# A change to a kernel

A Trainium2 kernel in raw Bass for eight cores. Each change is traced through the code before it is run; then its result is given, and at the end why.

## The inputs

From the reference program:

~~~python
kernel_name = 'mk_conv_attn_hybrid_d2_conv_nchw512_59d656'
~~~

The reference program's inputs, by name, type and shape, before any split over the cores:

~~~text
x: float32 [8, 512, 32, 32]
L0_conv_gn_w: float32 [512]
L0_conv_gn_b: float32 [512]
L0_conv_w_qkv: float32 [1536, 512]
L0_conv_b_qkv: float32 [1536]
L0_conv_w_proj: float32 [512, 512]
L0_conv_b_proj: float32 [512]
L1_attn_W_qkv: float32 [1536, 512]
L1_attn_b_qkv: float32 [1536]
L1_attn_W_out: float32 [512, 512]
L1_attn_b_out: float32 [512]
L1_ffn_qidx: int32 [512, 512]
L1_ffn_scales: float32 [4096]
L1_ffn_W: float32 [512, 512]
~~~

## The kernel

This version passes the check below. Parts that the changes do not touch are left out, as marked.

~~~python
from contextlib import ExitStack
import concourse.bass as bass
import numpy as np
from concourse import mybir
F32 = mybir.dt.float32
F32R = mybir.dt.float32r
I32 = mybir.dt.int32
ALU = mybir.AluOpType
ACT = mybir.ActivationFunctionType
AX_X = mybir.AxisListType.X
CORES = 8
P = 128
C, L = 512, 1024
CH = C // P
HEADS = 8
HD = C // HEADS
PAIRS = HEADS // 2
HALF = 512
SC = L // P
UNITS = PAIRS * SC
GROUPS = 32
GN_EPS = 1e-5
LN_EPS = 1e-5
NF4_BLOCK = 64
HI, LO = 0, 1
ALL_PASSES = (0, 1, 2)
SPLITS = ((HI, HI), (LO, HI), (HI, LO))
Q_SCALE = HD ** -0.5
NF4 = (-1.0, -0.6961928009986877, -0.5250730514526367, -0.39491748809814453, -0.28444138169288635,
       -0.18477343022823334, -0.09105003625154495, 0.0, 0.07958029955625534, 0.16093020141124725,
       0.24611230194568634, 0.33791524171829224, 0.44070982933044434, 0.5626170039176941,
       0.7229568362236023, 1.0)
QK_ORDER = [("K", 0, 0), ("Q", 0, 0), ("Q", 0, 1), ("K", 0, 1)]
QK_ORDER += [(kind, pair, half) for pair in range(1, PAIRS) for half in range(2) for kind in ("Q", "K")]
FIRST, SECOND, WHOLE = (0, 1), (2, 3), (0, 1, 2, 3)
PROLOGUE = QK_ORDER[:4] + [("V", 0)]
FILL = {
# ... lines 38 to 50 left out
W_MEAN_AT = (25, 26)
for _half, _k in enumerate(W_MEAN_AT):
    FILL[_k] = [(("W", _half), WHOLE)]
FILL_USERS = [(t, n % 4) for n, t in enumerate(PROLOGUE)]
_full = len(PROLOGUE)
for _k in sorted(FILL):
# ... lines 57 to 59 left out
        elif 0 in _chunks:
            FILL_USERS.append((_t, _full % 2))
            _full += 1
FILL_BANK = dict(FILL_USERS)
def fill_bank_user_before(tile):
    n = [t for t, _ in FILL_USERS].index(tile)
    earlier = [t for t, bank in FILL_USERS[:n] if bank == FILL_BANK[tile]]
    return earlier[-1] if earlier else None
def finished(k, place):
    return [t for t, chunks in FILL.get(k, [])[place:place + 1] if CH - 1 in chunks]
NF4_COUNTS = dict(enumerate((4, 2, 2, 3, 3, 2, 2, 2, 3, 3, 3, 3, 3, 2, 2, 2, 3, 2, 3, 3, 3, 2, 1, 1, 2, 2, 1), start=5))
NF4_STEPS, _done = {}, 0
for _k, _count in NF4_COUNTS.items():
    NF4_STEPS[_k] = range(_done, _done + _count)
    _done += _count
assert _done == len(NF4) * CH
NF4_ADDS = (len(NF4) - 1) * CH
W_SUM = {11: [(0, 1)], 13: [(0, 2)], 15: [(0, 3)], 17: [(1, 1)], 19: [(1, 2)], 21: [(1, 3)]}
W_CENTRE = {26: [(0, 0), (0, 1)], 27: [(0, 2), (0, 3)], 28: [(1, 0), (1, 1)], 29: [(1, 2), (1, 3)]}
W_HI = {29: (0,), 30: (1,), 31: (2, 3)}
EARLY_H = {29: 0, 30: 1}
WP_LO = {4 + c: c for c in range(CH)}
MAIN = ([("H", j) for j in range(8)] + [("K", n) for n in range(SC)] + [("V", n) for n in range(SC)]
        + [("WF", 0), ("WF", 1)] + [("M", p) for p in range(PAIRS)] + [("WF", 2), ("WF", 3)]
        + [("A", c) for c in range(CH)] + [("O", j) for j in range(8)] + [("Y", j) for j in range(8)])
MAIN_BANK = {t: n % 4 for n, t in enumerate(MAIN)}
LAST_PARTS = (slice(0, HALF // 2), slice(HALF // 2, HALF))
WARM_UP = 5
def program(nc, x, w_qk, w_v, w_proj, b_v0, vectors0, group_mean,
            w_kv, w_q, w_out, w_ffn, qidx, scales, b_k1, b_v1, vectors1, consts, out):
    with ExitStack() as ctx:
        def sem(name):
            return ctx.enter_context(nc.semaphore(name))
        KB = 1024
        base = -(-nc.sbuf_base // 32) * 32
        room = nc.sbuf_usable_end - base
        def place(name, at, shape, dt=F32):
            size = int(np.prod(shape[1:])) * 4
            assert at * KB + size <= room, (name, at * KB + size, room)
            return nc.alloc_sbuf_tensor_at(name, shape, dt, offset=base + int(at * KB))
# ... lines 100 to 112 left out
        nf4_q = place("nf4_q", 64, [P, CH, C], I32)
        nf4_w = place("nf4_w", 72, [P, CH, C])
# ... lines 115 to 130 left out
        raw_p = place("raw_p", 160, [P, CH, C])
        raw_qk = place("raw_qk", 176, [P, PAIRS, CH, 2 * P])
        a_sb = place("a_sb", 160, [P, 2, CH, L], F32R)
        a_whole = place("a_whole", 176, [P, CH, L])
        wffn = place("wffn", 160, [P, 2, CH, C], F32R)
        wlora = place("wlora", 176, [P, 2, CH, C], F32R)
        t2_split = place("t2_split", 160, [P, 2, CH, L], F32R)
        vs = place("vs", 192, [P, 2, 2 * HD])
        ones = place("ones", 192, [P, P], F32R)
        nf4_pick = place("nf4_pick", 193, [P, 4, C])
        bk_rows = place("bk_rows", 193, [P, C])
        bv1_rows = place("bv1_rows", 195, [P, C])
        ctx_sb = place("ctx_sb", 197, [P, PAIRS, P])
        k_max_run = place("k_max_run", 199, [P, C])
        bv0_rows = place("bv0_rows", 201, [P, C])
        total = place("total", 201, [P, HALF])
        w_total = [total, place("w_total1", 188, [P, HALF])]
        totals = [total, place("total1", 197, [P, HALF])]
        ob_parts = place("ob_parts", 193, [P, C])
        gmat = place("gmat", 203, [P, P])
        cst = place("cst", 203.5, [P, 3, P])
        MEAN_OF, ONES, IDENT = range(3)
        small_at = [205.0]
        def small(name, shape):
            at = small_at[0]
            small_at[0] += -(-int(np.prod(shape[1:])) * 4 // 32) * 32 / KB
            return place(name, at, shape)
        bias0 = small("bias0", [P, 5, CH])
        BQ, BK, BP, GW, GB = range(5)
        bias1 = small("bias1", [P, 2, CH])
        BQ1, BO1 = range(2)
        bq_scaled = small("bq_scaled", [P, CH])
        neg_half = small("neg_half", [P, CH])
        nf4_scale = small("nf4_scale", [P, CH, C // NF4_BLOCK])
        neg_max, row_sum, inv_sum = (small(n, [P, 2, 2]) for n in ("neg_max", "row_sum", "inv_sum"))
        st = small("st", [P, CH, 2, 6])
        mv = small("mv", [P, CH, 2])
        (g_mean, dev, dev2, spread, g_var, g_rstd, g_scale, g_tmp, g_shift, wl_sum, wl_mean, wq_sum, wq_mean, k_max,
         k_inv, m_bias, ob) = (small(n, [P, CH]) for n in (
             "g_mean", "dev", "dev2", "spread", "g_var", "g_rstd", "g_scale", "g_tmp", "g_shift", "wl_sum", "wl_mean",
             "wq_sum", "wq_mean", "k_max", "k_inv", "m_bias", "ob"))
        var_eps = small("var_eps", [P, 4, 4])
        rstd = small("rstd", [P, 4, 4])
        vec_split = place("vec_split", small_at[0], [P, 2, 4], F32R)
        s_ps = [ctx.enter_context(nc.psum_tensor(f"scores{h}", [P, L], F32)) for h in range(2)]
        pv_ps = ctx.enter_context(nc.psum_tensor("pv_ps", [P, L], F32))
        fill_ps = [ctx.enter_context(nc.psum_tensor(f"fill{i}", [P, HALF], F32)) for i in range(2)]
# ... lines 178 to 190 left out
        nf4_q_loaded, nf4_scale_loaded, wkv_loaded, rows1_loaded = (sem(n) for n in (
            "nf4_q_loaded", "nf4_scale_loaded", "wkv_loaded", "rows1_loaded"))
# ... lines 193 to 199 left out
            "wqk_hi", "wqk_split", "wv_hi", "wv_split", "wp_hi", "wp_split"))
        ready = {k: sem(f"{k}_tile_ready") for k in ("QK", "V", "W")}
        evacuated = {k: sem(f"{k}_tile_evacuated") for k in ("QK", "V", "W")}
        qk_tile_hi = sem("qk_tile_hi")
        scores_ready, max_ready, exp_done = ([sem(f"{n}{h}") for h in range(2)] for n in (
            "scores_ready", "max_ready", "exp_done"))
        inv_ready, vs_ready, pv_done, a_raw, a_hi, a_done = (sem(n) for n in (
            "inv_ready", "vs_ready", "pv_done", "a_raw", "a_hi", "a_done"))
        a_last = sem("a_last")
        nf4_picked, nf4_added, nf4_scaled = sem("nf4_picked"), sem("nf4_added"), sem("nf4_scaled")
        w_summed, wkv_hi, wkv_split = (sem(n) for n in ("w_summed", "wkv_hi", "wkv_split"))
        made = {k: sem(f"l1_{k}_made") for k in ("H", "K", "V", "WF", "M", "A", "O", "Y")}
        left = {k: sem(f"l1_{k}_left_psum") for k in ("H", "K", "V", "WF", "M", "A", "O", "Y")}
        t_hi, t_lo, t2_ready, t2_hi, t2_lo = (sem(n) for n in ("t_hi", "t_lo", "t2_ready", "t2_hi", "t2_lo"))
        ob_parted, total_ready, mean_ready, centred, squared, sq_total_ready = (sem(n) for n in (
            "ob_parted", "total_ready", "mean_ready", "centred", "squared", "sq_total_ready"))
        var_ready, eps_added, rstd_ready, diag_ready, rows_ready, rows_copied = (sem(n) for n in (
            "var_ready", "eps_added", "rstd_ready", "diag_ready", "rows_ready", "rows_copied"))
        max_taken, max_turned, k_max_ready, k_diag_ready, k_max_rows, k_shifted, k_exp = (sem(n) for n in (
# ... lines 219 to 230 left out
        def cols(half):
            return slice(half * HALF, (half + 1) * HALF)
        def tile_count(t):
            if t[0] in "QK":
                return "QK", QK_ORDER.index(t) + 1
            return t[0], t[1] + 1
        def left_fill_bank(t):
            kind, n = tile_count(t)
            return evacuated[kind], n * (CH if kind == "W" else 1)
        block = ctx.enter_context(nc.Block())
        @block.sync
        def _(sp):
            def copy_k(pair, half):
                sp.wait_ge(evacuated["QK"], tile_count(("K", pair, half))[1])
                c = cols(half)
                sp.dma_start(kk[64:128, 0, :, c].bitcast(F32), kk[0:64, 0, :, c].bitcast(F32)).then_inc(k_copied[half], 16)
                sp.dma_start(kk[0:64, 1, :, c].bitcast(F32), kk[64:128, 1, :, c].bitcast(F32)).then_inc(k_copied[half], 16)
# ... lines 248 to 265 left out
            sp.wait_ge(ready["V"], SC)
            sp.dma_start(nf4_q[:, :, :], qidx).then_inc(nf4_q_loaded, 16)
            sp.dma_start(nf4_scale[:, :, :], scales).then_inc(nf4_scale_loaded, 16)
            copy_k(1, 0)
            copy_k(1, 1)
            sp.wait_ge(ready["QK"], 8)
            sp.dma_start(wkv_raw[:, :, :], w_kv).then_inc(wkv_loaded, 16)
            for pair in range(2, PAIRS):
                for half in range(2):
                    copy_k(pair, half)
            sp.wait_ge(ready["QK"], 16)
            for i in range(CH):
                sp.dma_start(x_res[:, i, :], x[:, i, :]).then_inc(res_loaded[i], 16)
            sp.wait_ge(nf4_added, NF4_ADDS)
            sp.dma_start(bk_rows[:, :], b_k1.partition_broadcast(P)).then_inc(rows1_loaded, 16)
            sp.dma_start(bv1_rows[:, :], b_v1.partition_broadcast(P)).then_inc(rows1_loaded, 16)
            sp.wait_ge(wkv_split, CH)
            sp.dma_start(wffn_raw[:, :, :], w_ffn).then_inc(wffn_loaded, 16)
            sp.dma_start(wq[:, :, :], w_q).then_inc(wq_loaded, 16)
            sp.wait_ge(wl_hi, 1)
            sp.wait_ge(wl_split, 1)
            sp.dma_start(wo_raw[:, :, :], w_out).then_inc(wo_loaded, 16)
            for j in range(8):
                o, half = j % CH, j // CH
                for n, part in enumerate(LAST_PARTS if j == 7 else [slice(0, HALF)]):
                    sp.wait_ge(left["Y"], j + n + 1)
                    sp.dma_start(out[:, o, cols(half)][:, part], tok[:, o, cols(half)][:, part]).then_inc(stored, 16)
            sp.wait_ge(stored, 16 * 9)
        @block.tensor
        def _(pe):
            def split_product(out_ps, stationary, moving, steps=None, before_chunk=None):
                all_steps = [(c, a, m) for c in range(CH) for a, m in SPLITS]
                chunk = None
                for k in steps or range(len(all_steps)):
                    c, a, m = all_steps[k]
                    if before_chunk and c != chunk:
                        before_chunk(c)
                    chunk = c
                    mm = pe.matmul(out_ps, stationary(a, c), moving(m, c), start=(k == 0), stop=(k == len(all_steps) - 1))
                return mm
            def steps_of(chunks, passes=ALL_PASSES):
                return [len(SPLITS) * c + n for c in chunks for n in passes]
            def fill_tile(t, chunks, passes=ALL_PASSES):
                bank = tile_ps[FILL_BANK[t]]
                if 0 in chunks and 0 in passes and (before := fill_bank_user_before(t)):
                    pe.wait_ge(*left_fill_bank(before))
                steps = steps_of(chunks, passes)
                def input_ready(c, half):
                    if t in PROLOGUE:
                        pe.wait_ge(xn_hi, CH * half + c + 1)
                        if 2 in passes:
                            pe.wait_ge(xn_lo[c % 2], 2 * half + c // 2 + 1)
# ... lines 318 to 347 left out
            def values(k):
                pair, s = k // SC, k % SC
                pe.wait_ge(vs_ready, k + 1)
                for half in range(2):
                    if k == 0:
                        pe.wait_ge(evacuated["QK"], 4)
                    elif s == 0:
                        pe.wait_ge(a_raw, 2 * (pair - 1) + half + 1)
                    for h in range(2):
                        mm = pe.matmul(pv_ps[64 * h:64 * h + 64, cols(half)], vs[:, k % 2, h * HD:(h + 1) * HD],
                                       probs[:, k % 2, h, cols(half)], start=(s == 0), stop=(s == SC - 1))
                mm.then_inc(pv_done, 1)
            def main_bank(t):
                n = MAIN.index(t)
                if n >= 4:
                    kind, j = MAIN[n - 4]
                    pe.wait_ge(left[kind], j + 1)
                return main_ps[MAIN_BANK[t]]
# ... lines 366 to 405 left out
            def mean(job):
                pe.wait_ge(total_ready, job + 1)
                if job == 0:
                    pe.wait_ge(exp_done[1], UNITS)
                elif job == 2:
                    pe.wait_ge(rows_copied, 2)
                else:
                    pe.wait_ge(centred, CH * job)
                pe.matmul(rows_ps, cst[:, MEAN_OF, :], totals[job % 2][:, :], start=True, stop=True).then_inc(mean_ready, 1)
            def variance(job):
                pe.wait_ge(sq_total_ready, job + 1)
                for n in range(4):
                    mm = pe.matmul(var_ps[:, job, n:n + 1], totals[job % 2][:, n * P:(n + 1) * P], cst[:, MEAN_OF, 0:1], start=True, stop=True)
                mm.then_inc(var_ready, 1)
            def rows_of_diagonal(out_ps):
                for part in (HI, LO):
                    mm = pe.matmul(out_ps, ones[:, :], diag[:, part, :, :].rearrange("p a n -> p (a n)"), start=(part == HI),
                                   stop=(part == LO))
                return mm
            def rstd_to_rows(job):
                pe.wait_ge(diag_ready, job + 1)
                if job == 0:
                    pe.wait_ge(centred, CH * 2)
                elif job == 1:
                    pe.wait_ge(rows_copied, job)
                if job == 0:
                    pe.wait_ge(ones_made, 1)
                rows_of_diagonal(rstd_ps[job]).then_inc(rows_ready, 1)
            def tokens_product(kind, n, chunks):
                bank = main_bank((kind, n)) if 0 in chunks else main_ps[MAIN_BANK[kind, n]]
                pe.wait_ge(t_lo, CH * (n // 4 + 1))
                if kind == "K" and n == 0:
                    pe.wait_ge(wkv_split, CH)
                at = 0 if kind == "K" else C
                mm = split_product(bank, lambda a, c: t_split[:, a, c, n * P:(n + 1) * P], lambda m, c: wkv[:, m, c, at:at + C],
                                   steps_of(chunks))
                if CH - 1 in chunks:
                    mm.then_inc(made[kind], 1)
            def context(n):
                pe.wait_ge(left["V"], n + 1)
                pe.wait_ge(k_exp, n + 1)
                for p in range(PAIRS):
                    for h in range(2):
                        d = (2 * p + h) * HD
                        mm = pe.matmul(ctx_ps[64 * h:64 * h + 64, p, :], ke[:, n, d:d + HD], v1[:, n % 4, 2 * p + h, :],
                                       start=(n == 0 and p == 0), stop=(n == SC - 1), skip_group_check=True)
                mm.then_inc(ctx_made, 1)
            def ffn_matrix(d):
                bank = main_bank(("WF", d))
                if d == 0:
                    pe.wait_ge(wl_split, 1)
                    pe.wait_ge(wffn_split, 1)
                split_product(bank, lambda a, m: wlora[:, a, m, d * P:(d + 1) * P], lambda b, m: wffn[:, b, m, :])\
                    .then_inc(made["WF"], 1)
            def context_matrix(p):
                bank = main_bank(("M", p))
                pe.wait_ge(ctx_done, 1)
                pe.wait_ge(wq_centred, CH)
                pe.matmul(bank, ctx_sb[:, p, :], wq[:, p, :], start=True, stop=True).then_inc(made["M"], 1)
            def query_bias():
                for p in range(PAIRS):
                    mm = pe.matmul(vec_ps[:, 0, p:p + 1], ctx_sb[:, p, :], bias1[:, BQ1, p:p + 1], start=True, stop=True)
                mm.then_inc(mb_made, 1)
            def output_bias():
                pe.wait_ge(ob_parted, PAIRS)
                for o in range(CH):
                    mm = pe.matmul(vec_ps[:, 1, o:o + 1], ob_parts[:, o * P:(o + 1) * P], cst[:, ONES, 0:1], start=True, stop=True)
                mm.then_inc(ob_made, 1)
            def attention_matrix(c):
                bank = main_bank(("A", c))
                if c == 0:
                    pe.wait_ge(wo_split, 1)
                split_product(bank, lambda a, p: m1[:, a, p, c * P:(c + 1) * P], lambda m, p: wo[:, m, p, :],
                              before_chunk=(lambda p: pe.wait_ge(left["M"], p + 1)) if c == 0 else None).then_inc(made["A"], 1)
            def attention_out(j, chunks):
                o, half = j % CH, j // CH
                bank = main_bank(("O", j)) if 0 in chunks else main_ps[MAIN_BANK["O", j]]
                mm = split_product(bank, lambda a, c: a_mat[:, a, c, o * P:(o + 1) * P], lambda m, c: t_split[:, m, c, cols(half)],
                                   steps_of(chunks), (lambda c: pe.wait_ge(left["A"], c + 1)) if j == 0 else None)
                if CH - 1 in chunks:
                    mm.then_inc(made["O"], 1)
# ... lines 487 to 570 left out
        def _(act):
            def split_qk_weights(pair):
                act.wait_ge(qk_loaded[pair], 16)
                for n, scale in ((0, Q_SCALE), (P, 1.0)):
                    nc.scalar.activation(wqk[pair][:, HI, :, n:n + P], raw_qk[:, pair, :, n:n + P], ACT.Copy, scale=scale)\
                        .then_inc(qk_hi, 1)
# ... lines 577 to 594 left out
            def attention_hi(pair):
                act.wait_ge(pv_done, SC * (pair + 1))
                if pair == 0:
                    act.wait_ge(wp_split, CH)
                    act.wait_ge(qk_split, 2 * PAIRS)
                if pair < PAIRS - 1:
                    for half in range(2):
                        nc.scalar.activation(a_whole[:, pair, cols(half)], pv_ps[:, cols(half)], ACT.Copy).then_inc(a_raw, 1)
                else:
                    for half in range(2):
                        nc.scalar.activation(a_sb[:, HI, pair, cols(half)], pv_ps[:, cols(half)], ACT.Copy).then_inc(a_hi, 1)
            def attention_hi_of_raw(pair):
                for half in range(2):
                    act.wait_ge(a_raw, 2 * pair + half + 1)
                    nc.scalar.activation(a_sb[:, HI, pair, cols(half)], a_whole[:, pair, cols(half)], ACT.Copy).then_inc(a_hi, 1)
# ... lines 610 to 645 left out
            def token_hi(j):
                o, half = j % CH, j // CH
                act.wait_ge(left["H"], j + 1)
                nc.scalar.activation(t_split[:, HI, o, cols(half)], tok[:, o, cols(half)], ACT.Copy).then_inc(t_hi, 1)
            def square(job):
                for c in range(CH):
                    act.wait_ge(centred, CH * job + c + 1)
                    nc.scalar.activation(centred_t[:, c, :], centred_t[:, c, :], ACT.Square).then_inc(squared, 1)
            def copy_rows(job):
                act.wait_ge(rows_ready, job + 1)
                nc.scalar.activation(rstd_rows[job // 2][:, cols(job % 2)], rstd_ps[job], ACT.Copy).then_inc(rows_copied, 1)
            def matrix_hi(kind, n, dst, signal):
                act.wait_ge(made[kind], n + 1)
                nc.scalar.activation(dst[:, HI, n, :], main_ps[MAIN_BANK[kind, n]], ACT.Copy).then_inc(signal, 1)
            def row_sums(weights, sums, summed):
                for c in range(CH):
                    nc.scalar.activation(weights[:, c, :], weights[:, c, :], ACT.Copy, accum_out=sums[:, c:c + 1]).then_inc(summed, 1)
# ... lines 663 to 674 left out
            copy_rows(0)
            act.wait_ge(nf4_scaled, 1)
            row_sums(nf4_w, wl_sum, wl_summed)
            copy_rows(1)
            act.wait_ge(wl_centred, CH)
            nc.scalar.activation(wlora[:, HI, :, :], nf4_w[:, :, :], ACT.Copy).then_inc(wl_hi, 1)
            act.wait_ge(wq_loaded, 16)
            row_sums(wq, wq_sum, wq_summed)
# ... lines 683 to 696 left out
            def token2_hi(j):
                o, half = j % CH, j // CH
                act.wait_ge(t2_ready, j + 1)
                nc.scalar.activation(t2_split[:, HI, o, cols(half)], tok[:, o, cols(half)], ACT.Copy).then_inc(t2_hi, 1)
# ... lines 701 to 709 left out
        def _(dve):
            def split_qk_weights(pair):
                for n in range(2):
                    dve.wait_ge(qk_hi, 2 * pair + n + 1)
                    at = slice(n * P, (n + 1) * P)
                    hi, lo, raw = wqk[pair][:, HI, :, at].bitcast(F32), wqk[pair][:, LO, :, at], raw_qk[:, pair, :, at]
                    nc.vector.scalar_tensor_tensor(out=lo, in0=raw, scalar=(Q_SCALE, 1.0)[n], in1=hi, op0=ALU.mult,
                                                   op1=ALU.subtract).then_inc(qk_split, 1)
            def qk_tile(t):
# ... lines 719 to 721 left out
                for h in range(2):
# ... lines 723 to 728 left out
                    ins = nc.vector.scalar_tensor_tensor(out=dst, in0=ps[rows, :], scalar=add, in1=hi.bitcast(F32),
                                                         op0=ALU.add, op1=ALU.subtract)
                ins.then_inc(evacuated["QK"], 1)
            def v_tile(t):
                s = t[1]
                dve.wait_ge(ready["V"], s + 1)
                if s == 0:
                    dve.wait_ge(bv0_loaded, 16)
                    dve.wait_ge(wv_split, CH)
                nc.vector.tensor_tensor(v_sb[:, s, :], tile_ps[FILL_BANK[t]], bv0_rows[:, :], ALU.add)\
                    .then_inc(evacuated["V"], 1)
            def evacuate(tiles):
                for t in tiles:
                    if t[0] == "V":
                        v_tile(t)
                    elif t[0] in "QK":
                        qk_tile(t)
            def maximum(k, h):
                dve.wait_ge(scores_ready[h], k + 1)
                nc.vector.tensor_reduce(neg_max[:, k % 2, h:h + 1], s_ps[h][:, :], AX_X, ALU.max, negate=True)\
                    .then_inc(max_ready[h], 1)
            def nf4_step(step):
                level, quarter = step // CH, step % CH
                if step == 0:
                    dve.wait_ge(nf4_q_loaded, 16)
                add = step - CH
                if add >= 4:
                    dve.wait_ge(nf4_added, add - 3)
                dst = nf4_w[:, quarter, :] if level == 0 else nf4_pick[:, add % 4, :]
                nc.vector.tensor_scalar(dst, nf4_q[:, quarter, :], float(level), NF4[level], ALU.is_equal, ALU.mult)\
                    .then_inc(nf4_picked, 1)
            def w_sum(half, c):
                if c == 1:
                    dve.wait_ge(wkv_loaded, 16)
                    if half == 0:
                        dve.wait_ge(evacuated["V"], SC)
                    else:
                        dve.wait_ge(qk_split, 2 * PAIRS)
                else:
                    dve.wait_ge(w_summed, 3 * half + c - 1)
                nc.vector.tensor_tensor(w_total[half][:, :], wkv_raw[:, 0, cols(half)] if c == 1 else w_total[half][:, :],
                                        wkv_raw[:, c, cols(half)], ALU.add).then_inc(w_summed, 1)
            def w_centre(half, c):
                dve.wait_ge(ready["W"], half + 1)
                part = wkv_raw[:, c, cols(half)]
                nc.vector.tensor_tensor(part, part, tile_ps[FILL_BANK["W", half]], ALU.subtract)\
                    .then_inc(evacuated["W"], 1)
            nc.vector.memset(neg_half[:, :], -0.5).then_inc(const_made, 1)
            for i in range(CH):
                for half in range(2):
                    dve.wait_ge(x_loaded[i][half], 16)
                    nc.vector.bn_stats(st[:, i, half, :], x_in[:, i, cols(half)]).then_inc(stats_done, 1)
                dve.wait_ge(stats_done, 2 * (i + 1))
                ins = nc.vector.bn_aggr(mv[:, i, :], st[:, i, :, :])
            ins.then_inc(gn_chain, 1)
            dve.wait_ge(gn_tile, 1)
            nc.vector.tensor_tensor(dev[:, :], mv[:, :, 0], s_ps[0][:, 0:CH], ALU.subtract).then_inc(gn_chain, 1)
            nc.vector.tensor_copy(g_mean[:, :], s_ps[0][:, 0:CH]).then_inc(gn_chain, 1)
            dve.wait_ge(gn_chain, 2)
            nc.vector.tensor_tensor(dev2[:, :], dev[:, :], dev[:, :], ALU.mult).then_inc(gn_chain, 1)
            dve.wait_ge(gn_chain, 4)
            nc.vector.tensor_tensor(spread[:, :], dev2[:, :], mv[:, :, 1], ALU.add).then_inc(gn_chain, 1)
            dve.wait_ge(const_loaded, 32)
            nc.vector.tensor_scalar(bq_scaled[:, :], bias0[:, BQ, :], Q_SCALE, None, ALU.mult).then_inc(const_made, 1)
            nc.vector.tensor_tensor(g_tmp[:, :], g_mean[:, :], bias0[:, GW, :], ALU.mult).then_inc(gn_chain, 1)
            dve.wait_ge(gn_tile, 2)
            nc.vector.tensor_scalar(g_var[:, :], s_ps[1][:, 0:CH], GN_EPS, None, ALU.add).then_inc(gn_chain, 1)
            split_qk_weights(0)
            dve.wait_ge(gn_power, 1)
            nc.vector.tensor_tensor(g_tmp[:, :], g_tmp[:, :], g_rstd[:, :], ALU.mult).then_inc(gn_chain, 1)
            nc.vector.tensor_tensor(g_scale[:, :], g_rstd[:, :], bias0[:, GW, :], ALU.mult).then_inc(gn_chain, 1)
            dve.wait_ge(gn_chain, 9)
            nc.vector.tensor_tensor(g_shift[:, :], bias0[:, GB, :], g_tmp[:, :], ALU.subtract).then_inc(gn_chain, 1)
            dve.wait_ge(gn_chain, 10)
            for half in range(2):
                for c in range(CH):
                    nc.vector.tensor_scalar(xn_scaled[:, c, cols(half)], x_in[:, c, cols(half)], g_scale[:, c:c + 1],
                                            g_shift[:, c:c + 1], ALU.mult, ALU.add).then_inc(x_scaled, 1)
                    if c % 2 == 1:
                        dve.wait_ge(x_scaled, CH * half + c)
                        dve.wait_ge(xn_hi, CH * half + c)
                        nc.vector.tensor_tensor(xn[:, LO, c - 1, cols(half)], xn_scaled[:, c - 1, cols(half)], xn[:, HI, c - 1, cols(half)].bitcast(F32), ALU.subtract)\
                            .then_inc(xn_lo[0], 1)
            evacuate(PROLOGUE)
            for k in range(UNITS):
                maximum(k, 0)
                maximum(k, 1)
                evacuate(finished(k, 0))
                for step in NF4_STEPS.get(k, ()):
                    nf4_step(step)
                for half, c in W_SUM.get(k, ()):
                    w_sum(half, c)
                for half, c in W_CENTRE.get(k, ()):
                    w_centre(half, c)
                for h in range(2):
                    dve.wait_ge(exp_done[h], k + 1)
                if k >= 2:
                    dve.wait_ge(vs_ready, k - 1)
                nc.vector.reciprocal(inv_sum[:, k % 2, :], row_sum[:, k % 2, :]).then_inc(inv_ready, 1)
# ... lines 828 to 835 left out
            def token(j):
                o, half = j % CH, j // CH
                dve.wait_ge(made["H"], j + 1)
                dve.wait_ge(res_loaded[o], 16)
                nc.vector.scalar_tensor_tensor(out=tok[:, o, cols(half)], in0=main_ps[MAIN_BANK["H", j]],
                                               scalar=bias0[:, BP, o:o + 1], in1=x_res[:, o, cols(half)],
                                               op0=ALU.add, op1=ALU.add).then_inc(left["H"], 1)
            def token_lo(j):
                o, half = j % CH, j // CH
                dve.wait_ge(t_hi, j + 1)
                nc.vector.tensor_tensor(t_split[:, LO, o, cols(half)], tok[:, o, cols(half)],
                                        t_split[:, HI, o, cols(half)].bitcast(F32), ALU.subtract).then_inc(t_lo, 1)
            def centre(job):
                dve.wait_ge(mean_ready, job + 1)
                if job > 0:
                    dve.wait_ge(sq_total_ready, job)
                for c in range(CH):
                    nc.vector.tensor_tensor(centred_t[:, c, :], tok[:, c, cols(job % 2)], rows_ps, ALU.subtract)\
                        .then_inc(centred, 1)
            def add_eps(job):
                dve.wait_ge(var_ready, job + 1)
                nc.vector.tensor_scalar(var_eps[:, job, :], var_ps[:, job, :], LN_EPS, None, ALU.add).then_inc(eps_added, 1)
            def identity_times(vec, n):
                nc.vector.tensor_copy(vec_split[:, HI, :], vec).then_inc(vec_hi, 1)
                dve.wait_ge(vec_hi, n + 1)
                nc.vector.tensor_tensor(vec_split[:, LO, :], vec, vec_split[:, HI, :].bitcast(F32), ALU.subtract).then_inc(vec_lo, 1)
                dve.wait_ge(vec_lo, n + 1)
                return nc.vector.tensor_tensor(diag[:, :, :, :].rearrange("p s a n -> p (s a) n"),
                                               cst[:, IDENT, :].unsqueeze(1).to_broadcast([P, 8, P]),
                                               vec_split[:, :, :].bitcast(F32).rearrange("p s a -> p (s a)").unsqueeze(2)
                                               .to_broadcast([P, 8, P]), ALU.mult)
            def rstd_diagonal(job):
                dve.wait_ge(rstd_ready, job + 1)
                if job == 2:
                    dve.wait_ge(k_max_rows, 1)
                elif job > 0:
                    dve.wait_ge(rows_ready, job)
                identity_times(rstd[:, job, :], job if job < 2 else job + 1).then_inc(diag_ready, 1)
            def keys(n):
# ... lines 875 to 878 left out
                nc.vector.scalar_tensor_tensor(out=ke[:, n, :], in0=main_ps[MAIN_BANK["K", n]], scalar=rstd[:, n // 4, n % 4:n % 4 + 1],
                                               in1=bk_rows[:, :], op0=ALU.mult, op1=ALU.add).then_inc(left["K"], 1)
                if n > 0:
                    dve.wait_ge(left["K"], n + 1)
# ... lines 883 to 886 left out
            def vals(n):
                dve.wait_ge(made["V"], n + 1)
                if n == 0:
                    dve.wait_ge(ones_set, 1)
                elif n >= 4:
                    dve.wait_ge(ctx_made, n - 3)
                nc.vector.scalar_tensor_tensor(out=v1[:, n % 4, :, 0:HD],
                                               in0=main_ps[MAIN_BANK["V", n]].rearrange("p (h d) -> p h d", d=HD),
                                               scalar=rstd[:, n // 4, n % 4:n % 4 + 1],
                                               in1=bv1_rows[:, :].rearrange("p (h d) -> p h d", d=HD),
                                               op0=ALU.mult, op1=ALU.add).then_inc(left["V"], 1)
            def shift_keys(n):
                dve.wait_ge(k_max_rows, 1)
                nc.vector.tensor_tensor(ke[:, n, :], ke[:, n, :], kmax_ps, ALU.subtract).then_inc(k_shifted, 1)
            def matrix_lo(kind, n, dst, signal):
                dve.wait_ge(signal, n + 1)
                nc.vector.tensor_tensor(dst[:, LO, n, :], main_ps[MAIN_BANK[kind, n]], dst[:, HI, n, :].bitcast(F32),
                                        ALU.subtract).then_inc(left[kind], 1)
# ... lines 905 to 996 left out
            for o in range(CH):
                nc.vector.tensor_scalar(tok[:, o, :], tok[:, o, :], ob[:, o:o + 1], None, ALU.add).then_inc(biased, 1)
            for c in range(1, CH):
                matrix_lo("A", c, a_mat, a_mat_hi)
            def token2(j):
                o, half = j % CH, j // CH
                dve.wait_ge(made["O"], j + 1)
                dve.wait_ge(rows_copied, half + 1)
                if j >= 4:
                    dve.wait_ge(t2_ready, j - 3)
                nc.vector.tensor_tensor(scaled[:, j % 4, :], main_ps[MAIN_BANK["O", j]], rstd_rows[0][:, cols(half)], ALU.mult)\
                    .then_inc(left["O"], 1)
                dve.wait_ge(left["O"], j + 1)
                dve.wait_ge(biased, CH)
                part = tok[:, o, cols(half)]
                nc.vector.tensor_tensor(part, scaled[:, j % 4, :], part, ALU.add).then_inc(t2_ready, 1)
            def token2_lo(j):
                o, half = j % CH, j // CH
                dve.wait_ge(t2_hi, j + 1)
                nc.vector.tensor_tensor(t2_split[:, LO, o, cols(half)], tok[:, o, cols(half)],
                                        t2_split[:, HI, o, cols(half)].bitcast(F32), ALU.subtract).then_inc(t2_lo, 1)
            def result(j):
# ... lines 1019 to 1025 left out
                for n, (ps, part) in enumerate(parts):
                    dve.wait_ge(made["Y"], j + n + 1)
                    nc.vector.tensor_tensor(scaled[:, j % 4, part], ps, rstd_rows[1][:, cols(half)][:, part],
                                            ALU.mult).then_inc(scaled_ready, 1)
                    dve.wait_ge(scaled_ready, j + n + 1)
                    tokens = tok[:, o, cols(half)][:, part]
                    nc.vector.tensor_tensor(tokens, scaled[:, j % 4, part], tokens, ALU.add).then_inc(left["Y"], 1)
            token2(0)
            token2(1)
# ... lines 1035 to 1060 left out
        def _(pool):
            def power(dst, src):
                return nc.gpsimd.tensor_tensor(dst, src, neg_half[:, :], ALU.pow)
            pool.wait_ge(const_made, 1)
            pool.wait_ge(gn_chain, 7)
            power(g_rstd[:, :], g_var[:, :]).then_inc(gn_power, 1)
            for half in range(2):
                for c in range(1, CH, 2):
                    pool.wait_ge(x_scaled, CH * half + c + 1)
                    pool.wait_ge(xn_hi, CH * half + c + 1)
                    nc.gpsimd.tensor_tensor(xn[:, LO, c, cols(half)], xn_scaled[:, c, cols(half)], xn[:, HI, c, cols(half)].bitcast(F32), ALU.subtract)\
                        .then_inc(xn_lo[1], 1)
            for c in range(CH):
                pool.wait_ge(wv_hi, c + 1)
                nc.gpsimd.tensor_tensor(wv[:, LO, c, :], raw_v[:, c, :], wv[:, HI, c, :].bitcast(F32), ALU.subtract)\
                    .then_inc(wv_split, 1)
            def attention_lo(pair, half):
                pool.wait_ge(a_hi, 2 * pair + half + 1)
                nc.gpsimd.tensor_tensor(a_sb[:, LO, pair, cols(half)], a_whole[:, pair, cols(half)],
                                        a_sb[:, HI, pair, cols(half)].bitcast(F32), ALU.subtract).then_inc(a_done, 1)
            def w_lo(c):
                pool.wait_ge(wkv_hi, c + 1)
                nc.gpsimd.tensor_tensor(wkv[:, LO, c, :], wkv_raw[:, c, :], wkv[:, HI, c, :].bitcast(F32), ALU.subtract)\
                    .then_inc(wkv_split, 1)
            for k in range(UNITS):
                pair, s = k // SC, k % SC
                pool.wait_ge(inv_ready, k + 1)
                if pair == 0:
                    pool.wait_ge(evacuated["V"], s + 1)
                if k >= 2:
                    pool.wait_ge(pv_done, k - 1)
                nc.gpsimd.tensor_tensor(vs[:, k % 2, :].rearrange("p (h d) -> p h d", h=2),
                                        v_sb[:, s, pair * P:(pair + 1) * P].rearrange("p (h d) -> p h d", h=2),
                                        inv_sum[:, k % 2, :].unsqueeze(2).to_broadcast([P, 2, HD]), ALU.mult).then_inc(vs_ready, 1)
                for step in NF4_STEPS.get(k, ()):
                    add = step - CH
                    if add < 0:
                        continue
                    pool.wait_ge(nf4_picked, step + 1)
                    if add >= CH:
                        pool.wait_ge(nf4_added, add - CH + 1)
                    part = nf4_w[:, step % CH, :]
                    nc.gpsimd.tensor_tensor(part, part, nf4_pick[:, add % 4, :], ALU.add).then_inc(nf4_added, 1)
                if k in WP_LO:
                    c = WP_LO[k]
                    pool.wait_ge(wp_hi, 1)
                    nc.gpsimd.tensor_tensor(wp[:, LO, c, :], raw_p[:, c, :], wp[:, HI, c, :].bitcast(F32), ALU.subtract)\
                        .then_inc(wp_split, 1)
                if k > SC and k % SC in (3, 4):
                    attention_lo(k // SC - 1, k % SC - 3)
            for c in range(CH - 1):
                w_lo(c)
            def add_chunk(job, squares, c):
                half, buffer, before = job % 2, totals[job % 2], 4 * (job // 2) + (2 if squares else 0)
                if squares:
                    pool.wait_ge(squared, CH * job + c + 1)
                    if c == 1:
                        pool.wait_ge(mean_ready, job + 1)
                else:
                    pool.wait_ge(left["H"] if job < 2 else t2_ready, CH * half + c + 1)
                    if c == 1 and job == 0:
                        pool.wait_ge(ready["W"], 2)
                    elif c == 1 and job > 1:
                        pool.wait_ge(var_ready, job - 1)
                        pool.wait_ge(mb_made, 1)
                if c > 1:
                    pool.wait_ge(pool_sum[half], before + c - 1)
                done = pool_sum[half] if c < CH - 1 else (sq_total_ready if squares else total_ready)
                part = [centred_t[:, i, :] if squares else tok[:, i, cols(half)] for i in (0, c)]
                nc.gpsimd.tensor_tensor(buffer[:, :], part[0] if c == 1 else buffer[:, :], part[1], ALU.add).then_inc(done, 1)
            def reciprocal_deviation(job):
                pool.wait_ge(eps_added, job + 1)
                power(rstd[:, job, :], var_eps[:, job, :]).then_inc(rstd_ready, 1)
            def sums(job, squares):
                for c in range(1, CH):
                    add_chunk(job, squares, c)
            def norm_statistics(first):
                sums(first, True)
                sums(first + 1, False)
                reciprocal_deviation(first)
                sums(first + 1, True)
                reciprocal_deviation(first + 1)
            pool.wait_ge(nf4_added, NF4_ADDS)
            sums(0, False)
            w_lo(CH - 1)
            norm_statistics(0)
            pool.wait_ge(left["H"], 8)
            nc.gpsimd.memset(v1[:, :, :, HD:HD + 1], 1.0).then_inc(ones_set, 1)
            pool.wait_ge(var_ready, 2)
            nc.gpsimd.memset(ctx_sb[:, :, :], 0.0).then_inc(ctx_cleared, 1)
            pool.wait_ge(nf4_scale_loaded, 16)
            blocks = nf4_w[:, :, :].rearrange("p c (k n) -> p (c k) n", n=NF4_BLOCK)
            nc.gpsimd.tensor_tensor(blocks, blocks, nf4_scale[:, :, :].rearrange("p c k -> p (c k)").unsqueeze(2)
                                    .to_broadcast([P, CH * C // NF4_BLOCK, NF4_BLOCK]), ALU.mult).then_inc(nf4_scaled, 1)
            pool.wait_ge(wffn_hi, 1)
            nc.gpsimd.tensor_tensor(wffn[:, LO, :, :], wffn_raw[:, :, :], wffn[:, HI, :, :].bitcast(F32), ALU.subtract)\
                .then_inc(wffn_split, 1)
            pool.wait_ge(wl_hi, 1)
            nc.gpsimd.tensor_tensor(wlora[:, LO, :, :], nf4_w[:, :, :], wlora[:, HI, :, :].bitcast(F32), ALU.subtract)\
                .then_inc(wl_split, 1)
            pool.wait_ge(wo_hi, 1)
            nc.gpsimd.tensor_tensor(wo[:, LO, :, :], wo_raw[:, :, :], wo[:, HI, :, :].bitcast(F32), ALU.subtract)\
                .then_inc(wo_split, 1)
            sums(2, False)
            norm_statistics(2)
def kernel(**inputs):
    import concourse.bacc as bacc
    from concourse.bass_utils import run_bass_kernel_spmd
    def chunked(m):
        return np.ascontiguousarray(m.reshape(-1, P, m.shape[-1]).transpose(1, 0, 2))
    def columns(*vectors):
        return np.ascontiguousarray(np.stack([v.reshape(CH, P).T for v in vectors], axis=1))
# ... lines 1173 to 1202 left out
    args = [nc.dram_tensor(k, v.shape, mybir.dt.from_np(v.dtype), kind="ExternalInput").ap() for k, v in in_maps[0].items()]
    args.append(nc.dram_tensor("out_0", (P, CH, L), F32, kind="ExternalOutput").ap())
# ... lines 1205 to 1209 left out
~~~

## The check

Each version is built for the chip and then run in the instruction-level simulator with its race detector on. The run must end, and the outputs must be finite and agree with the reference within bounds. A version can fail by a data race, a semaphore race, a deadlock, NaN or inf, wrong values, a read of memory that it has not written, or a refusal by the build. The simulator fills memory that was never written with NaN and refuses most reads of bytes that still belong to an earlier tile. The race detector takes semaphore waits and drains, with what follows from them, as order. Queue order serves between TensorE's matmuls and transposes, except in the row-tile case below; on another engine it does not order a compute instruction's write after an earlier compute instruction's read, whatever the distance. It also counts as data races, when nothing orders them, two engines on one PSUM bank and 32-partition quadrant, reads included; two matmuls from different row tiles of one tiling mode into one bank and quadrant; and two Pool instructions in which different Q7 cores both read or both write the same 16 partitions, the cores being counted from each operand's start partition. A wait on an engine's compute instruction covers its earlier compute instructions. Most reads of SBUF or PSUM bytes last written under another tensor's name are refused, padding included.

## Change 1, to the kernel above

~~~diff
--- before.py
+++ after.py
@@ -67,13 +67,18 @@
     return earlier[-1] if earlier else None
 def finished(k, place):
     return [t for t, chunks in FILL.get(k, [])[place:place + 1] if CH - 1 in chunks]
-NF4_COUNTS = dict(enumerate((4, 2, 2, 3, 3, 2, 2, 2, 3, 3, 3, 3, 3, 2, 2, 2, 3, 2, 3, 3, 3, 2, 1, 1, 2, 2, 1), start=5))
-NF4_STEPS, _done = {}, 0
-for _k, _count in NF4_COUNTS.items():
-    NF4_STEPS[_k] = range(_done, _done + _count)
-    _done += _count
-assert _done == len(NF4) * CH
-NF4_ADDS = (len(NF4) - 1) * CH
+NF4_LINES = ((6, "A"), (8, "B"), (4, "A"), (10, "B"), (2, "A"), (12, "B"), (0, "A"), (14, "B"))
+NF4_SLOT = (None, 3, 0, 1, 2, 0, 1, 2)
+PIECES = len(NF4_LINES)
+NF4_SLOPE = tuple(float(np.float32(NF4[first + 1] - NF4[first])) for first, _ in NF4_LINES)
+NF4_TOTAL = PIECES * CH
+NF4_PER_UNIT, NF4_FIRST_UNIT = 2, 5
+def nf4_steps(k):
+    at = (k - NF4_FIRST_UNIT) * NF4_PER_UNIT
+    return range(max(at, 0), max(0, min(at + NF4_PER_UNIT, NF4_TOTAL)))
+def nf4_folds(k):
+    at = (k - NF4_FIRST_UNIT - 1) * NF4_PER_UNIT - 1
+    return range(max(at, 0), max(0, min(at + NF4_PER_UNIT, NF4_TOTAL)))
 W_SUM = {11: [(0, 1)], 13: [(0, 2)], 15: [(0, 3)], 17: [(1, 1)], 19: [(1, 2)], 21: [(1, 3)]}
 W_CENTRE = {26: [(0, 0), (0, 1)], 27: [(0, 2), (0, 3)], 28: [(1, 0), (1, 1)], 29: [(1, 2), (1, 3)]}
 W_HI = {29: (0,), 30: (1,), 31: (2, 3)}
@@ -137,7 +142,7 @@
         t2_split = place("t2_split", 160, [P, 2, CH, L], F32R)
         vs = place("vs", 192, [P, 2, 2 * HD])
         ones = place("ones", 192, [P, P], F32R)
-        nf4_pick = place("nf4_pick", 193, [P, 4, C])
+        nf4_line = place("nf4_line", 193, [P, 4, C])
         bk_rows = place("bk_rows", 193, [P, C])
         bv1_rows = place("bv1_rows", 195, [P, C])
         ctx_sb = place("ctx_sb", 197, [P, PAIRS, P])
@@ -161,6 +166,7 @@
         BQ1, BO1 = range(2)
         bq_scaled = small("bq_scaled", [P, CH])
         neg_half = small("neg_half", [P, CH])
+        nf4_zero = small("nf4_zero", [P, 1])
         nf4_scale = small("nf4_scale", [P, CH, C // NF4_BLOCK])
         neg_max, row_sum, inv_sum = (small(n, [P, 2, 2]) for n in ("neg_max", "row_sum", "inv_sum"))
         st = small("st", [P, CH, 2, 6])
@@ -206,7 +212,7 @@
         inv_ready, vs_ready, pv_done, a_raw, a_hi, a_done = (sem(n) for n in (
             "inv_ready", "vs_ready", "pv_done", "a_raw", "a_hi", "a_done"))
         a_last = sem("a_last")
-        nf4_picked, nf4_added, nf4_scaled = sem("nf4_picked"), sem("nf4_added"), sem("nf4_scaled")
+        nf4_lined, nf4_folded, nf4_scaled, nf4_zero_set = (sem(n) for n in ("nf4_lined", "nf4_folded", "nf4_scaled", "nf4_zero_set"))
         w_summed, wkv_hi, wkv_split = (sem(n) for n in ("w_summed", "wkv_hi", "wkv_split"))
         made = {k: sem(f"l1_{k}_made") for k in ("H", "K", "V", "WF", "M", "A", "O", "Y")}
         left = {k: sem(f"l1_{k}_left_psum") for k in ("H", "K", "V", "WF", "M", "A", "O", "Y")}
@@ -276,7 +282,7 @@
             sp.wait_ge(ready["QK"], 16)
             for i in range(CH):
                 sp.dma_start(x_res[:, i, :], x[:, i, :]).then_inc(res_loaded[i], 16)
-            sp.wait_ge(nf4_added, NF4_ADDS)
+            sp.wait_ge(nf4_folded, NF4_TOTAL)
             sp.dma_start(bk_rows[:, :], b_k1.partition_broadcast(P)).then_inc(rows1_loaded, 16)
             sp.dma_start(bv1_rows[:, :], b_v1.partition_broadcast(P)).then_inc(rows1_loaded, 16)
             sp.wait_ge(wkv_split, CH)
@@ -747,16 +753,30 @@
                 dve.wait_ge(scores_ready[h], k + 1)
                 nc.vector.tensor_reduce(neg_max[:, k % 2, h:h + 1], s_ps[h][:, :], AX_X, ALU.max, negate=True)\
                     .then_inc(max_ready[h], 1)
-            def nf4_step(step):
-                level, quarter = step // CH, step % CH
+            def nf4_fold(step):
+                c, j = step // PIECES, step % PIECES
                 if step == 0:
-                    dve.wait_ge(nf4_q_loaded, 16)
-                add = step - CH
-                if add >= 4:
-                    dve.wait_ge(nf4_added, add - 3)
-                dst = nf4_w[:, quarter, :] if level == 0 else nf4_pick[:, add % 4, :]
-                nc.vector.tensor_scalar(dst, nf4_q[:, quarter, :], float(level), NF4[level], ALU.is_equal, ALU.mult)\
-                    .then_inc(nf4_picked, 1)
+                    dve.wait_ge(nf4_zero_set, 1)
+                table = nf4_w[:, c, :]
+                upper = nf4_line[:, NF4_SLOT[1], :]
+                if j == PIECES - 1:
+                    dve.wait_ge(nf4_folded, step)
+                    nc.vector.scalar_tensor_tensor(out=table, in0=table, scalar=0.0, in1=upper, op0=ALU.min, op1=ALU.add)\
+                        .then_inc(nf4_folded, 1)
+                    return
+                first, part = NF4_LINES[j + 1]
+                line = nf4_line[:, NF4_SLOT[j + 1], :]
+                dve.wait_ge(nf4_lined, PIECES * c + j + 2)
+                if part == "B":
+                    if j > 0:
+                        dve.wait_ge(nf4_folded, step - 1)
+                    before = nf4_zero[:, 0:1].to_broadcast([P, C]) if j == 0 else upper
+                    ins = nc.vector.scalar_tensor_tensor(out=upper, in0=line, scalar=NF4[first], in1=before, op0=ALU.add, op1=ALU.max)
+                else:
+                    if j > 1:
+                        dve.wait_ge(nf4_folded, step - 1)
+                    ins = nc.vector.scalar_tensor_tensor(out=table, in0=line, scalar=NF4[first], in1=table, op0=ALU.add, op1=ALU.min)
+                ins.then_inc(nf4_folded, 1)
             def w_sum(half, c):
                 if c == 1:
                     dve.wait_ge(wkv_loaded, 16)
@@ -774,6 +794,7 @@
                 nc.vector.tensor_tensor(part, part, tile_ps[FILL_BANK["W", half]], ALU.subtract)\
                     .then_inc(evacuated["W"], 1)
             nc.vector.memset(neg_half[:, :], -0.5).then_inc(const_made, 1)
+            nc.vector.memset(nf4_zero[:, :], 0.0).then_inc(nf4_zero_set, 1)
             for i in range(CH):
                 for half in range(2):
                     dve.wait_ge(x_loaded[i][half], 16)
@@ -814,8 +835,8 @@
                 maximum(k, 0)
                 maximum(k, 1)
                 evacuate(finished(k, 0))
-                for step in NF4_STEPS.get(k, ()):
-                    nf4_step(step)
+                for step in nf4_folds(k):
+                    nf4_fold(step)
                 for half, c in W_SUM.get(k, ()):
                     w_sum(half, c)
                 for half, c in W_CENTRE.get(k, ()):
@@ -1078,6 +1099,21 @@
                 pool.wait_ge(a_hi, 2 * pair + half + 1)
                 nc.gpsimd.tensor_tensor(a_sb[:, LO, pair, cols(half)], a_whole[:, pair, cols(half)],
                                         a_sb[:, HI, pair, cols(half)].bitcast(F32), ALU.subtract).then_inc(a_done, 1)
+            def nf4_line_of(step):
+                c, j = step // PIECES, step % PIECES
+                first, slope = NF4_LINES[j][0], NF4_SLOPE[j]
+                if NF4_LINES[j] == (6, "A"):
+                    first = 7
+                if step == 0:
+                    pool.wait_ge(nf4_q_loaded, 16)
+                if j == 1 and c > 0:
+                    pool.wait_ge(nf4_folded, PIECES * c)
+                elif 2 <= j <= 4 and c > 0:
+                    pool.wait_ge(nf4_folded, PIECES * (c - 1) + j + 3)
+                elif j > 4:
+                    pool.wait_ge(nf4_folded, PIECES * c + j - 3)
+                dst = nf4_w[:, c, :] if NF4_SLOT[j] is None else nf4_line[:, NF4_SLOT[j], :]
+                nc.gpsimd.tensor_scalar(dst, nf4_q[:, c, :], -float(first), slope, ALU.add, ALU.mult).then_inc(nf4_lined, 1)
             def w_lo(c):
                 pool.wait_ge(wkv_hi, c + 1)
                 nc.gpsimd.tensor_tensor(wkv[:, LO, c, :], wkv_raw[:, c, :], wkv[:, HI, c, :].bitcast(F32), ALU.subtract)\
@@ -1092,15 +1128,8 @@
                 nc.gpsimd.tensor_tensor(vs[:, k % 2, :].rearrange("p (h d) -> p h d", h=2),
                                         v_sb[:, s, pair * P:(pair + 1) * P].rearrange("p (h d) -> p h d", h=2),
                                         inv_sum[:, k % 2, :].unsqueeze(2).to_broadcast([P, 2, HD]), ALU.mult).then_inc(vs_ready, 1)
-                for step in NF4_STEPS.get(k, ()):
-                    add = step - CH
-                    if add < 0:
-                        continue
-                    pool.wait_ge(nf4_picked, step + 1)
-                    if add >= CH:
-                        pool.wait_ge(nf4_added, add - CH + 1)
-                    part = nf4_w[:, step % CH, :]
-                    nc.gpsimd.tensor_tensor(part, part, nf4_pick[:, add % 4, :], ALU.add).then_inc(nf4_added, 1)
+                for step in nf4_steps(k):
+                    nf4_line_of(step)
                 if k in WP_LO:
                     c = WP_LO[k]
                     pool.wait_ge(wp_hi, 1)
@@ -1140,7 +1169,6 @@
                 reciprocal_deviation(first)
                 sums(first + 1, True)
                 reciprocal_deviation(first + 1)
-            pool.wait_ge(nf4_added, NF4_ADDS)
             sums(0, False)
             w_lo(CH - 1)
             norm_statistics(0)
@@ -1149,6 +1177,7 @@
             pool.wait_ge(var_ready, 2)
             nc.gpsimd.memset(ctx_sb[:, :, :], 0.0).then_inc(ctx_cleared, 1)
             pool.wait_ge(nf4_scale_loaded, 16)
+            pool.wait_ge(nf4_folded, NF4_TOTAL)
             blocks = nf4_w[:, :, :].rearrange("p c (k n) -> p (c k) n", n=NF4_BLOCK)
             nc.gpsimd.tensor_tensor(blocks, blocks, nf4_scale[:, :, :].rearrange("p c k -> p (c k)").unsqueeze(2)
                                     .to_broadcast([P, CH * C // NF4_BLOCK, NF4_BLOCK]), ALU.mult).then_inc(nf4_scaled, 1)
~~~

### Trace

1. Hunks in order.
- Constants: `NF4_STEPS` and `NF4_ADDS` become `NF4_LINES` (8 lines), `NF4_SLOT`, `NF4_SLOPE`, `NF4_TOTAL` = 32, `nf4_steps`, `nf4_folds`.
- `nf4_pick` becomes `nf4_line`, same place (193 to 201 KiB, slots of 2 KiB).
- `nf4_zero` [P,1] joins the small area.
- Semaphores: `nf4_lined`, `nf4_folded`, `nf4_zero_set` replace `nf4_picked` and `nf4_added`.
- SP waits `nf4_folded` 32 before the row DMAs.
- DVE: `nf4_step` becomes `nf4_fold`; one new memset; the unit loop calls folds.
- Pool: `nf4_line_of` replaces the adds; the `NF4_ADDS` wait goes; a `nf4_folded` wait precedes the scaling.

2. Values. Are the lines a correct table for q = 0..15? Group A has firsts 6, 4, 2, 0 with slopes about 0.0910, 0.0997, 0.1302, 0.3038 (concave, so min). Group B has 8, 10, 12, 14 with 0.0814, 0.0918, 0.1219, 0.2770 (convex, so max with 0).
- q=5: line 6 gives -0.1821, line 4 gives -0.1848; the min is right.
- q=4: line 4 -0.2844, line 2 -0.2647; right.
- q=3: line 4 -0.3841, line 2 -0.3949; right.
- q=1: line 0 -0.6962, line 2 -0.6553; right.
- q=7: line 6 is exactly 0 since `first = 7`, others positive; line 8 gives -0.0018, clipped to 0.
- q=10: line 8 gives 0.2423, line 10 gives 0.2461; right.
- q=12: line 10 0.4297, line 12 0.4407. q=13: line 14 0.4460, below 0.5626. q=14: line 12 0.6845, line 14 0.7230.
For q≥8 the A lines are positive, so `min 0` removes them. The j=0 line needs no constant because it is anchored at the zero. Only last-bit rounding differs.

3. Schedule. `nf4_steps`: k=5 gives 0,1; k=12 gives 14,15; k=20 gives 30,31. `nf4_folds`: k=5 gives range(0,0); k=6 gives 0; k=7 gives 1,2; k=21 gives 29,30; k=22 gives 31. All 32 run on both sides.

4. Does each fold see its line? Fold s waits `PIECES * c + j + 2` = s+2, so line s+1 is complete. Fold 0 reads slot 3 (line 1) after lined 2. Fold 1 reads slot 0 and the table of line 0, both covered by lined 3. Fold 30 waits lined 32. Fold 31 waits folded 31 and uses no new line.

5. DVE read after write on its own results. The Trainium skill's VectorE page says the DRAIN does not make this safe, so waits matter. `upper`: folds 0, 2, 4, 6; fold 2 waits folded 1, fold 4 waits 3, fold 6 waits 5. Each covers the preceding B fold. `table`: fold 3 waits folded 2, fold 5 waits 4; fold 1 follows a Pool write. Fold 7 waits 7, covering both. For c=1, fold 10 waits 9, covering fold 8; the same spacing holds to c=3.

6. Does Pool overwrite a slot too soon? Line 5 reuses slot 0 (line 2, fold 1) and waits folded 8c+2. Line 6 waits 8c+3 for fold 2; line 7 waits 8c+4 for fold 3. In the next chunk, line 2 waits 8(c-1)+5 (fold 4 read line 5), line 3 waits +6, line 4 waits +7. Line 1 waits 8c, after fold 7 read slot 3. Line 0 writes a fresh quarter. Fold 8 overwriting `upper` after fold 7 is ordered through line 9.

7. Deadlock? Pool's tightest wait is line 9 at k=9: folded 8, i.e. fold 7. DVE runs folds 7 and 8 at k=10, before reciprocal 10. Fold 7 needs only folded 7; `maximum(10, h)` needs scores 10. Pool has already sent vs_ready 10 in unit 9, so `values(9)` is free. The same shape recurs at k=13 and k=17; no `w_lo`, `WP_LO` or `attention_lo` job sits behind Pool in those units (4 to 7, and 11, 12, 19, 20, 27, 28). The `scores` and `fill_tile` bodies are partly left out; place-0 tiles had to finish before reciprocal k+1 already, since DVE's `evacuate(finished(k, 0))` stands before the reciprocal of its unit. DVE's folds at k=7 need lines 2,3 from Pool k=6, which depends on reciprocal 6 only. No cycle in the printed lines.

8. First writes. Pool at k=5 writes `nf4_w` and slot 3 after `nf4_q_loaded` 16 and inv_ready 6. The old DVE writes had the same DMA wait. The DMA follows `ready["V"]` 8, and inv_ready 6 covers DVE's earlier work. The placements of the former occupants are left out, so that is as far as it goes.

9. Removed waits. `sums(1, ...)` writes `total1` at 197, slot 2, last read by fold 30. Pool waited inv_ready 32 in the loop, which follows fold 31 in DVE order; this closes it. That chain includes lined 32, so Pool's own line writes are ordered too. `bk_rows` and `bv1_rows` wait folded 32. `k_max_run` at 199 overlaps slot 3; keys come after `made["K"]`, which PE issues after `t_lo` from DVE, later than fold 31. `ctx_sb` is behind Pool's waits.

10. `nf4_q` is now read by Pool. The last read, line 31, is covered by fold 30's wait at k=21, earlier than the old last DVE read at k=31, so later overwriters gain slack. Scaling waits folded 32 before it reads `nf4_w`.

11. Operands and space. Pool `tensor_scalar` reads int32 SBUF and writes fp32 SBUF, no PSUM. The Trainium skill does not say that this form is refused. All start partitions are 0, so each Q7 core keeps its own partitions. DVE folds have two SBUF inputs in one quadrant; outputs alias inputs exactly. `nf4_zero` is memset and waited for at fold 0. Small area: 96+32+32+32+32+128+96+192+32+544+64+64+32 = 1376 bytes, from 209920 to 211296. Against 208 KiB = 212992 that leaves 1696 bytes, less the base offset; growth is 32 bytes.

12. Semaphores: `nf4_lined` rises only on Pool, `nf4_folded` only on DVE, each by 1 in queue order, so no wait is ambiguous.

13. Weighing: no fault was found. The riskiest new access is Pool's write of line 9 into slot 3, which still serves as `upper`; `pool.wait_ge(nf4_folded, PIECES * c)` closes it. Remaining risk lies in left-out placements and the int32 Pool operand. The forecast is a pass.

Verdict before the run: it passes the check (chance of passing: 86 in 100).

### Result

The version passed the check. It also gave the right result on a Trainium2 chip.

## Why change 1 passed

A near version deadlocked:

~~~text
DeadlockException: Deadlock detected!
simulate(): machine quiescent with 22 timeline(s) still parked — deadlock:
  Core 0: DVE waits for PL, PL waits for DVE.
  Core 0: DVE is stuck at I-2669 (TensorScalarPtr, kernel.py:775): nf4_lined (Sem165) is 2 and must be >= 3. PL I-3446 (TensorScalarPtr, kernel.py:1113) would add 1, but comes 2 instructions after I-3444, where PL is stuck; 29 more instructions would add to it.
  Core 0: PL is stuck at I-3444 (EventSemaphore, just before kernel.py:1125): inv_ready (Sem158) is 6 and must be >= 7. DVE I-2673 (Reciprocal, kernel.py:845) would add 1, but comes 2 instructions after I-2669, where DVE is stuck; 25 more instructions would add to it.
[cut]
~~~

From that version to this one:

~~~diff
--- before.py
+++ after.py
@@ -76,4 +76,7 @@
 def nf4_steps(k):
     at = (k - NF4_FIRST_UNIT) * NF4_PER_UNIT
+    return range(max(at, 0), max(0, min(at + NF4_PER_UNIT, NF4_TOTAL)))
+def nf4_folds(k):
+    at = (k - NF4_FIRST_UNIT - 1) * NF4_PER_UNIT - 1
     return range(max(at, 0), max(0, min(at + NF4_PER_UNIT, NF4_TOTAL)))
 W_SUM = {11: [(0, 1)], 13: [(0, 2)], 15: [(0, 3)], 17: [(1, 1)], 19: [(1, 2)], 21: [(1, 3)]}
@@ -833,5 +836,5 @@
                 maximum(k, 1)
                 evacuate(finished(k, 0))
-                for step in nf4_steps(k - 1):
+                for step in nf4_folds(k):
                     nf4_fold(step)
                 for half, c in W_SUM.get(k, ()):
~~~

The weakest place is a circle between two in-order queues. In unit k DVE folds before its `reciprocal`, which raises `inv_ready` to k+1. Pool emits its two lines of unit k only after `pool.wait_ge(inv_ready, k + 1)`. A fold in unit k may therefore need only lines from Pool's unit k-1 or earlier, and 2(k-5) of those exist. That rule follows from the code.

`at = (k - NF4_FIRST_UNIT - 1) * NF4_PER_UNIT - 1` makes 2(k-6) the last fold of unit k. By `dve.wait_ge(nf4_lined, PIECES * c + j + 2)` it needs at most 2(k-6)+2 = 2(k-5) lines, exactly the supply.

The near version called `nf4_steps(k - 1)`, so unit 6 ran folds 0 and 1. Fold 1 needs `nf4_lined` 3, and Pool had sent lines 0 and 1. The message shows this: I-2669 sees 2 and needs 3. Pool's I-3444 sees `inv_ready` 6 and needs 7, which the reciprocal I-2673 behind the fold would give. The extra `- 1` moves fold 1 to unit 7.

Pool's reverse wait also holds: line 9 in unit 9 needs `nf4_folded` 8. Fold 7 supplies it at the start of unit 10's folds and needs no line itself.

The trace in hindsight. The forecast was right. Step 7 decided it: folds at k=7 need lines 2 and 3 from Pool's k=6. It tested this side at one unit only and gave no bound for every k; step 13 ranked Pool's reverse wait on line 9 first, not the margin the near run broke.

Step 2 has five wrong last digits: the slopes "0.0910" and "0.0814" are 0.0911 and 0.0813, "-0.2647" is -0.2648, "-0.6553" is -0.6552, "0.4460" is 0.4459; no min or max changes. Step 4's "Fold s waits s+2" fails for folds 7, 15, 23 and 31, which wait only on `nf4_folded`. Step 7's "depends on reciprocal 6 only" is too narrow: in unit 6 Pool also waits for `evacuated["V"]` 7 and `pv_done` 5 before its lines.

Steps 7 and 8 leaned on left-out bodies and placements. The pass settles those doubts for the simulator; the build and the right result on the chip settle the int32 Pool operand.

To carry over. When a producer and a consumer on two in-order queues also exchange a per-unit signal, count for every unit how many items the consumer needs before it sends that signal against how many the producer has sent by the end of the previous unit. An offset of one item decides between an exact fit and a deadlock.
